# A change to a kernel

A Trainium2 kernel in raw Bass. Each change is traced through the code before it is run; then its result is given, and at the end why.

## The inputs

From the reference program:

~~~python
kernel_name = 'mk_conv_preact_d1_conv_nchw256_r2_d849b3'
_drawn_inputs = setup_inputs
def setup_inputs(seed: int=0):
    np.random.seed(seed)
    _w = jnp.asarray
    def _rec_inputs():
        import jax
        import jax.numpy as jnp
        _gk = jax.random.key(seed)
        x = -0.0002091 + 1 * jax.random.normal(jax.random.fold_in(_gk, 1), (32, 128, 56, 56), jnp.float32)
        return x
    x = _rec_inputs()
    def _L0_conv_setup():
        import jax, jax.numpy as jnp
        import numpy as np
        THRESHOLD = 0.05
        def _quantize(weight, Wp, Wn):
            max_val = jnp.max(jnp.abs(weight))
            safe_max = jnp.where(max_val > 0, max_val, jnp.ones_like(max_val))
            w_norm = jnp.where(max_val > 0, weight / safe_max, weight)
            delta = THRESHOLD * jnp.max(jnp.abs(w_norm))
            tern = jnp.where(w_norm > delta, 1.0, jnp.where(w_norm < -delta, -1.0, 0.0)).astype(weight.dtype)
            wq = jnp.where(tern > 0, Wp[0] * tern, jnp.where(tern < 0, Wn[0] * tern, tern))
            return wq
        key = jax.random.key(seed)
        k1, k2, k3 = jax.random.split(key, 3)
        x = jax.random.normal(k1, (32, 128, 56, 56), dtype=jnp.float32)
        weight = jax.random.normal(k2, (128, 128, 3, 3), dtype=jnp.float32) * 0.05
        bias = jax.random.normal(k3, (128,), dtype=jnp.float32) * 0.01
        Wp = jnp.ones((1,), dtype=jnp.float32)
        Wn = jnp.ones((1,), dtype=jnp.float32)
        return {'x': x, 'weight': weight, 'bias': bias, 'Wp': Wp, 'Wn': Wn}
    _L0_conv_all = _L0_conv_setup()
    _L0_conv_in = {k: v for k, v in _L0_conv_all.items() if k in ('weight', 'bias', 'Wp', 'Wn')}
    del _L0_conv_all
    return {'x': x, 'L0_conv_weight': _L0_conv_in['weight'], 'L0_conv_bias': _L0_conv_in['bias'], 'L0_conv_Wp': _L0_conv_in['Wp'], 'L0_conv_Wn': _L0_conv_in['Wn']}
def setup_inputs(seed=0):
    import zlib
    import numpy as np
    out = dict(_drawn_inputs(seed))
    spreads = {}
    factors = {'L0_conv_bias': 174.019}
    for name, (base, spread) in spreads.items():
        noise = np.random.default_rng([zlib.crc32(name.encode()), seed]).standard_normal(out[name].shape)
        drawn = base * np.exp(spread * noise) if base else spread * noise
        out[name] = jnp.asarray(drawn.astype(out[name].dtype))
    for name, factor in factors.items():
        out[name] = (out[name] * factor).astype(out[name].dtype)
    return out
~~~

## The kernel

This version passes the check below. Parts that the changes do not touch are left out, as marked.

~~~python
from contextlib import ExitStack
import concourse.bass as bass
from concourse import mybir
P = 128
GROUPS = 32
EPS = 1e-5
THRESHOLD = 0.05
NORM_SCALE = 256.0
X_BUFS = 4
HALVES = 2
C, D, A, B = range(4)
EVEN, ODD = range(2)
BANKS = 4
VAR_COL, MEAN_COL = 510, 511
# ... lines 15 to 20 stand in the diff
F32 = mybir.dt.float32
I32 = mybir.dt.int32
AX_X = mybir.AxisListType.X
def conv_preact_kernel(nc, x, weight, bias, wp, wn, out):
    N_IMG, CH, H, W = x.shape
    TAPS = 3
    PAIRS = H // 2
    ROWS = PAIRS // HALVES
    COLS = ROWS * W
# ... lines 30 to 32 left out
    assert CH == P and weight.shape == (P, P, TAPS, TAPS) and PAIRS % HALVES == 0
    assert N_IMG % X_BUFS == 0 and N_IMG >= 2 * X_BUFS
    assert PAIRS % BANKS == 0 and BANK_COLS <= VAR_COL and TAPS * P <= PSUM_BANK
    x_dram = x.rearrange("n c h w -> n c (h w)")
    out_dram = out.rearrange("n c h w -> n c (h w)")
    with ExitStack() as ctx:
        def sb(name, shape, dt=F32):
            return ctx.enter_context(nc.sbuf_tensor(name, shape, dt))
        def sem(name):
            return ctx.enter_context(nc.semaphore(name))
        x_sb = [sb(f"x{b}", [P, H, W]) for b in range(X_BUFS)]
        plane = [sb(f"plane{j}", [P, PAIRS, W]) for j in range(4)]
        parts = sb("parts", [P, 2, 4, 2, PAIRS, W], F16)
        c_sb = sb("c_sb", [P, BANKS, BANK_ROWS, W])
        d_sb = sb("d_sb", [P, BANKS, BANK_ROWS, W])
        y_sb = [sb(f"y{b}", [P, H, W]) for b in range(2)]
        junk = sb("junk", [P, H * W], F16)
# ... lines 50 to 60 stand in the diff
        w_consts = sb("w_consts", [P, 8])
        bias_sb = sb("bias_sb", [P, 1])
        wp_sb = sb("wp_sb", [P, 1])
        wn_sb = sb("wn_sb", [P, 1])
        equal = sb("equal", [P, 1])
        differ = sb("differ", [1, 1], I32)
        no_bias = sb("no_bias", [P, 1])
# ... lines 68 to 73 stand in the diff
        std = sb("std", [P, X_BUFS])
        rstd0 = sb("rstd0", [P, X_BUFS])
        newton = sb("newton", [P, X_BUFS])
        norm_scale = sb("norm_scale", [P, X_BUFS])
        even_ps = ctx.enter_context(nc.psum_tensor("even_rows", [P, BANKS * PSUM_BANK], F32))
        odd_ps = ctx.enter_context(nc.psum_tensor("odd_rows", [P, BANKS * PSUM_BANK], F32))
        STATS_BANK = (BANKS - 1) * PSUM_BANK
        var_ps = odd_ps[:, STATS_BANK + VAR_COL:STATS_BANK + VAR_COL + 1]
        mean_ps = odd_ps[:, STATS_BANK + MEAN_COL:STATS_BANK + MEAN_COL + 1]
        def product_ps(odd, b0=0, b1=BANKS):
            banks = (odd_ps if odd else even_ps)[:].rearrange("p (b c) -> p b c", c=PSUM_BANK)
            return banks[:, b0:b1, 0:BANK_COLS].rearrange("p b (r w) -> p b r w", w=W)
        x_loaded = [sem(f"x_loaded{b}") for b in range(X_BUFS)]
        prev_loaded = [sem(f"prev_loaded{b}") for b in range(X_BUFS)]
        residual_added = [[sem(f"residual_added{b}_{h}") for h in range(HALVES)] for b in range(2)]
        y_stored = [[sem(f"y_stored{b}_{h}") for h in range(HALVES)] for b in range(2)]
        w_loaded = sem("w_loaded")
        scalars_loaded = sem("scalars_loaded")
# ... lines 92 to 103 stand in the diff
        mean_summed = sem("mean_summed")
        negmean_ready = sem("negmean_ready")
        sumsq_ready = sem("sumsq_ready")
        var_summed = sem("var_summed")
        var_ready = sem("var_ready")
        std_ready = sem("std_ready")
        rstd_ready = sem("rstd_ready")
        newton_ready = sem("newton_ready")
        scale_of_x_ready = sem("scale_of_x_ready")
        edges_ready = sem("edges_ready")
        plane_ready = [sem(f"plane_ready{j}") for j in range(4)]
        hi_ready = [sem(f"hi_ready{j}") for j in range(4)]
        lo_ready = [sem(f"lo_ready{j}") for j in range(4)]
        product_done = [sem(f"product_done{j}") for j in range(4)]
        c_ready = sem("c_ready")
        d_ready = sem("d_ready")
        even_done = sem("even_done")
        last_residual = sem("last_residual")
        odd_done = sem("odd_done")
        def wait(eng, s, value):
            if not (isinstance(value, int) and value <= 0):
                eng.wait_ge(s, value)
        class Image:
            def __init__(self, q, j):
                self.buf = j % X_BUFS
                self.turn = q + j // X_BUFS
                self.pair = j % 2
                self.q, self.j = q, j
            def count(self, per=1, plus=0):
                return self.q * (per * X_BUFS) + (self.j * per + plus)
            def pair_turns(self, per, plus=0):
                return self.q * (per * X_BUFS // 2) + (self.j // 2 * per + plus)
            def half(self, h, per=1, plus=0):
                return self.count(HALVES * per, h * per + plus)
        def slots(p, eng, emit):
            q0 = p * N_IMG // X_BUFS
            def edge_slot(k):
                emit(*[Image(q0, k + d) if 0 <= k + d < N_IMG else None for d in range(-1, 3)])
            for k in range(-1, 2):
                edge_slot(k)
            with eng.Fori(q0, q0 + N_IMG // X_BUFS - 1) as q:
                for j in range(2, X_BUFS + 2):
# ... lines 146 to 166 stand in the diff
                def in_dram(t, img, h):
# ... lines 168 to 176 stand in the diff
                        sp.wait_ge(odd_done, img.half(h, 1, 1))
                    else:
                        sp.wait_ge(residual_added[img.pair][h], residuals(img, 16))
                    sp.dma_start(in_dram(out_dram, img, h), half_of(y_sb[img.pair], h)).then_inc(y_stored[img.pair][h], 16)
                def load_first_output(img):
                    for s in plane_ready + [edges_ready, sumsq_ready]:
                        sp.wait_ge(s, img.count(plus=1))
                    for h in range(HALVES):
# ... lines 185 to 192 stand in the diff
                    if prev:
                        store(prev, 0, last=not now)
                        store(prev, 1, last=not now)
                    if p and nxt:
                        load_first_output(nxt)
                slots(p, sp, emit)
                for b in range(2):
                    for h in range(HALVES):
                        sp.wait_ge(y_stored[b][h], (p + 1) * N_IMG // 2 * 16)
            run(0)
            sp.wait_ge(flag_ready, 1)
            with sp.If(sp.value_load(differ[0:1, 0:1], min_val=0, max_val=1) != 0):
                run(1)
        @block.gpsimd
# ... lines 207 to 230 stand in the diff
                def add_residual(img, h):
                    written = img.half(h, 1, 1)
# ... lines 233 to 239 stand in the diff
                        pool.wait_ge(prev_loaded[img.buf], loaded)
                    y, r = (t[:, 2 * ROWS * h:2 * ROWS * (h + 1), :].rearrange("p h w -> p (h w)")
                            for t in (y_sb[img.pair], x_sb[img.buf]))
                    pool.dma_start(y, r, accum_op=ALU.add).then_inc(residual_added[img.pair][h], 16)
                def add_last_residual(img, odd):
                    if p:
                        pool.wait_ge(prev_loaded[img.buf], (img.turn - N_IMG // X_BUFS) * 32 + 32)
                    t, ready = ((d_sb, d_ready), (c_sb, c_ready))[odd]
                    pool.wait_ge(ready, img.count(plus=1))
                    for h in range(HALVES):
                        half = t[:, 2 * h:2 * h + 2]
                        nc.gpsimd.tensor_tensor(half, half, rows_of(x_sb[img.buf], h, odd), ALU.add).then_inc(last_residual, 1)
                def emit(prev, now, nxt, far):
                    if nxt:
                        difference_b(nxt, after_c=now)
# ... lines 255 to 259 left out
                        add_last_residual(now, EVEN)
                slots(p, pool, emit)
            run(0)
            pool.wait_ge(flag_ready, 1)
            with pool.If(pool.value_load(differ[0:1, 0:1], min_val=0, max_val=1) != 0):
# ... lines 265 to 270 stand in the diff
                def copy_c(img):
                    if p == 0:
                        act.wait_ge(scale_ready, 1)
                        act.wait_ge(scalars_loaded, 48)
                    act.wait_ge(product_done[C], img.half(HALVES - 1, 1, 1))
                    wait(act, odd_done, img.half(0))
                    nc.scalar.activation(c_sb[:], product_ps(EVEN), ACT.Identity, bias=(no_bias if p else bias_sb)[:, 0:1],
                                         scale=out_scale[:, p, 0:1]).then_inc(c_ready, 1)
                def copy_d(img):
                    act.wait_ge(product_done[D], img.half(HALVES - 1, 1, 1))
                    wait(act, even_done, img.half(0))
                    nc.scalar.activation(d_sb[:], product_ps(ODD), ACT.Identity, bias=(no_bias if p else bias_sb)[:, 0:1],
                                         scale=out_scale[:, p, 1:2]).then_inc(d_ready, 1)
                def make_hi(img, j):
                    act.wait_ge(scale_of_x_ready, img.count(plus=1))
                    act.wait_ge(plane_ready[j], img.count(plus=1))
                    if j in (A, B):
                        act.wait_ge(edges_ready, img.count(plus=1))
                    wait(act, product_done[j], img.count(HALVES, -HALVES))
                    nc.scalar.activation(part(img, j, HI), plane[j][:], ACT.Copy,
                                         scale=norm_scale[:, b_slice(img)]).then_inc(hi_ready[j], 1)
                def sum_x(img):
                    act.wait_ge(x_loaded[img.buf], img.turn * 32 + 32)
# ... lines 294 to 299 stand in the diff
                    nc.scalar.activation(neg2mean[:, b], mean_ps, ACT.Copy, scale=2.0)
                    nc.scalar.activation(negmean[:, b], mean_ps, ACT.Copy).then_inc(negmean_ready, 1)
                def edges(img):
                    act.wait_ge(negmean_ready, img.count(plus=1))
                    for j in (A, B):
                        wait(act, lo_ready[j], img.count())
                    xs, bias = x_sb[img.buf], negmean[:, b_slice(img)]
                    nc.scalar.activation(plane[A][:, 0, :], xs[:, 1, :], ACT.Identity, bias=bias)
                    nc.scalar.activation(plane[B][:, PAIRS - 1, :], xs[:, H - 2, :], ACT.Identity,
                                         bias=bias).then_inc(edges_ready, 1)
                def sum_squares(img):
                    act.wait_ge(negmean_ready, img.count(plus=1))
                    act.wait_ge(sum_ready, img.count(plus=1))
                    nc.scalar.activation(junk[:], x_sb[img.buf][:].rearrange("p h w -> p (h w)"), ACT.Square,
                                         bias=negmean[:, b_slice(img)],
                                         accum_out=sums[:, img.buf, 0:1]).then_inc(sumsq_ready, 1)
                def root(img):
                    act.wait_ge(var_ready, img.count(plus=1))
                    nc.scalar.activation(std[:, b_slice(img)], neg_var[:, b_slice(img)], ACT.Sqrt,
                                         scale=-1.0).then_inc(std_ready, 1)
# ... lines 320 to 347 stand in the diff
                            take_mean(far)
                        if nxt:
                            make_hi(nxt, D)
                        if far:
                            sum_squares(far)
# ... lines 353 to 360 left out
        def _(dve):
            nc.vector.memset(no_bias[:], 0.0).then_inc(zero_ready, 1)
            steps = [0]
            def step(ins):
                steps[0] += 1
                ins.then_inc(w_step, 1)
                dve.wait_ge(w_step, steps[0])
            dve.wait_ge(w_loaded, 16)
            pos = w_pos[:].rearrange("p c h w -> p (c h w)")
            neg = w_neg[:].rearrange("p c h w -> p (c h w)")
            nc.vector.tensor_reduce(w_absmax[:], w_raw, AX_X, ALU.max, apply_absolute_value=True).then_inc(w_max_local, 1)
            dve.wait_ge(scalars_loaded, 48)
            nc.vector.tensor_tensor(differ[:], wp_sb[0:1, :], wn_sb[0:1, :], ALU.not_equal).then_inc(flag_ready, 1)
            nc.vector.tensor_scalar(out_scale[:, 0, 0:1], wp_sb[:], 1.0 / NORM_SCALE, None, ALU.mult)
            nc.vector.tensor_scalar(out_scale[:, 0, 1:2], wp_sb[:], -1.0 / NORM_SCALE, None, ALU.mult)
# ... lines 376 to 382 stand in the diff
            step(nc.vector.reciprocal(col[2], col[1]))
            nc.vector.tensor_scalar(w_raw, w_raw, col[2], None, ALU.mult)
# ... lines 385 to 402 stand in the diff
                        wait(dve, product_done[j], p * N_IMG * HALVES)
                        dve.wait_ge(w_turned, 4 * p + j + 1)
                        nc.vector.tensor_copy(w_lhsT[:, j].rearrange("p k c -> p (k c)"), turned_ps(j)).then_inc(w_ready, 1)
                def plane_free(img, j):
                    dve.wait_ge(x_loaded[img.buf], img.turn * 32 + 32)
                    wait(dve, lo_ready[j], img.count())
                def make_c(img):
                    dve.wait_ge(negmean_ready, img.count(plus=1))
                    plane_free(img, C)
                    xs = x_sb[img.buf]
                    nc.vector.scalar_tensor_tensor(plane[C][:], xs[:, 0:H:2, :], neg2mean[:, b_slice(img)],
                                                   xs[:, 1:H:2, :], ALU.add, ALU.add).then_inc(plane_ready[C], 1)
                def make_d(img):
                    plane_free(img, D)
                    xs = x_sb[img.buf]
                    nc.vector.tensor_tensor(plane[D][:], xs[:, 1:H:2, :], xs[:, 0:H:2, :],
                                            ALU.subtract).then_inc(plane_ready[D], 1)
                def make_a(img):
                    plane_free(img, A)
                    odd = x_sb[img.buf][:, 1:H:2, :]
                    nc.vector.tensor_tensor(plane[A][:, 1:, :], odd[:, 1:, :], odd[:, 0:PAIRS - 1, :],
                                            ALU.subtract).then_inc(plane_ready[A], 1)
                def variance(img, after_mean=None):
                    dve.wait_ge(var_summed, img.count(plus=1))
                    if after_mean:
                        dve.wait_ge(mean_summed, after_mean.count(plus=1))
                    by = (NORM_SCALE / 2) ** -2
                    nc.vector.tensor_scalar(neg_var[:, b_slice(img)], var_ps, by, -EPS * by,
                                            ALU.mult, ALU.add).then_inc(var_ready, 1)
                def first_rstd(img):
                    b = b_slice(img)
                    dve.wait_ge(std_ready, img.count(plus=1))
                    nc.vector.reciprocal(rstd0[:, b], std[:, b]).then_inc(rstd_ready, 1)
                def newton_factor(img):
                    b = b_slice(img)
                    dve.wait_ge(rstd_ready, img.count(plus=1))
                    nc.vector.tensor_scalar(newton[:, b], rstd0[:, b], rstd0[:, b], neg_var[:, b],
                                            ALU.mult, ALU.mult).then_inc(newton_ready, 1)
                def scale_of_x(img):
                    b = b_slice(img)
                    dve.wait_ge(newton_ready, img.count(plus=1))
                    nc.vector.tensor_scalar(norm_scale[:, b], newton[:, b], 3.0, rstd0[:, b],
                                            ALU.add, ALU.mult).then_inc(scale_of_x_ready, 1)
                def make_lo(img, j):
# ... lines 447 to 452 stand in the diff
                    dve.wait_ge(ready, img.count(plus=1))
                    if last:
                        dve.wait_ge(last_residual, 2 * HALVES * p + h + (1 if odd else 1 + HALVES))
                    wait(dve, y_stored[img.pair][h], img.pair_turns(16))
                    nc.vector.scalar_tensor_tensor(rows_of(y_sb[img.pair], h, odd), product_ps(odd, 2 * h, 2 * h + 2),
                                                   out_scale[:, p, 0:1], other[:, 2 * h:2 * h + 2],
# ... lines 459 to 485 stand in the diff
                            first_rstd(nxt)
                            newton_factor(nxt)
                            scale_of_x(nxt)
                        make_lo(nxt, C)
                    if now:
                        for odd in (EVEN, ODD):
# ... lines 492 to 516 stand in the diff
                                     skip_group_check=not start).then_inc(mean_summed, 1)
                def sum_var(img, start):
                    pe.wait_ge(sumsq_ready, img.count(plus=1))
                    nc.tensor.matmul(var_ps, group_mean[:], sums[:, img.buf, 0:1], start=start, stop=True,
                                     skip_group_check=not start).then_inc(var_summed, 1)
                def multiply(img, prod, b):
                    odd = prod in (D, B)
                    for kw, which in ((1, HI), (0, HI), (0, LO), (2, HI), (2, LO), (1, LO)):
                        to, of = max(1 - kw, 0), max(kw - 1, 0)
                        n = W - abs(kw - 1)
                        ins = nc.tensor.matmul(product_ps(odd, b, b + 1)[:, 0, :, to:to + n], w_lhsT[:, prod, kw, :],
                                               part(img, prod, which)[:, b * BANK_ROWS:(b + 1) * BANK_ROWS, of:of + n],
                                               start=(kw, which) == (1, HI) and prod in (C, D), stop=(kw, which) == (1, LO),
                                               skip_group_check=prod in (A, B))
                    if b % 2:
                        ins.then_inc(product_done[prod], 1)
                def emit(prev, now, nxt, far):
                    first_slot, second_slot = not now and not prev, now and not prev
# ... lines 535 to 552 stand in the diff
                        wait(pe, odd_done, now.half(0))
                        if second_slot:
                            pe.wait_ge(var_ready, now.count(plus=1))
                            sum_mean(nxt, start=True)
                        elif nxt:
                            sum_var(nxt, start=True)
                        pe.wait_ge(lo_ready[D], now.count(plus=1))
                        multiply(now, D, 0)
                        multiply(now, D, 1)
                        multiply(now, D, 2)
                        if second_slot:
                            pe.wait_ge(negmean_ready, nxt.count(plus=1))
                        elif nxt:
                            pe.wait_ge(var_ready, nxt.count(plus=1))
                        multiply(now, D, 3)
                        pe.wait_ge(lo_ready[A], now.count(plus=1))
                        pe.wait_ge(c_ready, now.count(plus=1))
# ... lines 570 to 575 stand in the diff
                        if far:
                            sum_mean(far, start=False)
                        multiply(now, B, 0)
                        multiply(now, B, 1)
                        multiply(now, B, 2)
                        if second_slot:
                            pe.wait_ge(var_ready, nxt.count(plus=1))
                        if far:
# ... lines 584 to 590 stand in the diff
                run(1)
_INS = ['x', 'L0_conv_weight', 'L0_conv_bias', 'L0_conv_Wp', 'L0_conv_Wn']
def kernel(**inputs):
    import numpy as _np
    import concourse.bacc as _bacc
    from concourse import mybir as _mybir
# ... lines 597 to 608 left out
~~~

## The check

Each version is built for the chip and then run in the instruction-level simulator with its race detector on. The run must end, and the outputs must be finite and agree with the reference within bounds. A version can fail by a data race, a semaphore race, a deadlock, NaN or inf, wrong values, a read of memory that it has not written, or a refusal by the build. The simulator fills memory that was never written with NaN and refuses most reads of bytes that still belong to an earlier tile.

## Change 1, to the kernel above

~~~diff
--- before.py
+++ after.py
@@ -15,6 +15,7 @@
 HI, LO = range(2)
 PSUM_BANK = 512
 WARM_UP = 11
+TURNS = (0.5, -0.5, -1.0)
 ALU = mybir.AluOpType
 ACT = mybir.ActivationFunctionType
 F16 = mybir.dt.float16
@@ -50,11 +51,9 @@
         w_raw = y_sb[1][:].rearrange("p h w -> p (h w)")[:, 0:P * TAPS * TAPS]
         w_pos = sb("w_pos", [P, P, TAPS, TAPS], F16)
         w_neg = sb("w_neg", [P, P, TAPS, TAPS], F16)
-        w_sum = sb("w_sum", [P, TAPS, P], F16)
-        w_mid = sb("w_mid", [P, TAPS, P], F16)
-        w_comb = sb("w_comb", [P, 4, TAPS, P], F16)
         w_lhsT = sb("w_lhsT", [P, 4, TAPS, P], F16)
-        ident = sb("ident", [P, P], F16)
+        turn = sb("turn", [P, len(TURNS), P], F16)
+        ident = sb("ident", [P, P])
         group_mean = sb("group_mean", [P, P])
         w_absmax = sb("w_absmax", [P, 1])
         w_max = sb("w_max", [P, 1])
@@ -68,6 +67,7 @@
         root_of_zero = sb("root_of_zero", [P, 1])
         out_scale = sb("out_scale", [P, 2, 2])
         sums = sb("sums", [P, X_BUFS, 2])
+        first_sum = sb("first_sum", [P, 1])
         negmean = sb("negmean", [P, X_BUFS])
         neg2mean = sb("neg2mean", [P, X_BUFS])
         neg_var = sb("neg_var", [P, X_BUFS])
@@ -92,12 +92,15 @@
         consts_step = sem("consts_step")
         consts_ready = sem("consts_ready")
         w_max_local = sem("w_max_local")
-        w_max_ready = sem("w_max_ready")
+        w_max_turned = sem("w_max_turned")
+        half_x_loaded = sem("half_x_loaded")
+        half_hi_ready = sem("half_hi_ready")
+        half_lo_ready = sem("half_lo_ready")
         w_step = sem("w_step")
         flag_ready = sem("flag_ready")
         scale_ready = sem("scale_ready")
         zero_ready = sem("zero_ready")
-        w_comb_ready = sem("w_comb_ready")
+        w_ternary = sem("w_ternary")
         w_turned = sem("w_turned")
         w_ready = sem("w_ready")
         sum_ready = sem("sum_ready")
@@ -146,21 +149,20 @@
                     emit(*[Image(q, j + d) for d in range(-1, 3)])
             for k in range(N_IMG - X_BUFS + 2, N_IMG + 1):
                 edge_slot(k)
+        w_max_ps = odd_ps[:, PSUM_BANK:PSUM_BANK + P]
         def turned_ps(j):
             return even_ps[:, j * PSUM_BANK:j * PSUM_BANK + TAPS * P]
         def b_slice(img):
             return slice(img.buf, img.buf + 1)
         def part(img, j, which):
             return parts[:, img.pair, j, which]
+        def half_rows(t, h):
+            return t[:, h * ROWS:(h + 1) * ROWS, :]
         def rows_of(t, h, odd):
             return t[:].rearrange("p (b r o) w -> p b r o w", b=BANKS, o=2)[:, 2 * h:2 * h + 2, :, odd, :]
         block = ctx.enter_context(nc.Block())
         @block.sync
         def _(sp):
-            sp.dma_start(w_raw, weight.rearrange("o i h w -> o (i h w)")).then_inc(w_loaded, 16)
-            sp.dma_start(bias_sb[:], bias.rearrange("(c a) -> c a", a=1)).then_inc(scalars_loaded, 16)
-            sp.dma_start(wp_sb[:], wp.rearrange("(a b) -> a b", a=1).broadcast_to([P, 1])).then_inc(scalars_loaded, 16)
-            sp.dma_start(wn_sb[:], wn.rearrange("(a b) -> a b", a=1).broadcast_to([P, 1])).then_inc(scalars_loaded, 16)
             def run(p):
                 def half_of(t, h):
                     return t[:, 2 * ROWS * h:2 * ROWS * (h + 1), :].rearrange("p h w -> p (h w)")
@@ -168,9 +170,10 @@
                     return t[img.count(plus=-p * N_IMG)][:, h * 2 * COLS:(h + 1) * 2 * COLS]
                 def residuals(img, plus):
                     return img.pair_turns(16, plus - 16 * p * (img.pair == (N_IMG - 1) % 2))
-                def load(img, h):
+                def load(img, h, first=False):
                     wait(sp, residual_added[img.pair][h], residuals(img, 16 - 16 * (X_BUFS // 2)))
-                    sp.dma_start(half_of(x_sb[img.buf], h), in_dram(x_dram, img, h)).then_inc(x_loaded[img.buf], 16)
+                    loaded = half_x_loaded if first and h == 0 else x_loaded[img.buf]
+                    sp.dma_start(half_of(x_sb[img.buf], h), in_dram(x_dram, img, h)).then_inc(loaded, 16)
                 def store(img, h, last):
                     if last:
                         sp.wait_ge(even_done, img.half(h, 1, 1))
@@ -185,8 +188,8 @@
                         sp.dma_start(half_of(x_sb[img.buf], h), in_dram(out_dram, img, h)).then_inc(prev_loaded[img.buf], 16)
                 def emit(prev, now, nxt, far):
                     if nxt and not now:
-                        load(nxt, 0)
-                        load(nxt, 1)
+                        load(nxt, 0, first=True)
+                        load(nxt, 1, first=True)
                     if far:
                         load(far, 0)
                         load(far, 1)
@@ -207,24 +210,25 @@
         def _(pool):
             nc.gpsimd.memset(group_mean[:], -1.0 / GROUP_N).then_inc(consts_step, 1)
             nc.gpsimd.memset(ident[:], 0.0).then_inc(consts_step, 1)
-            pool.wait_ge(consts_step, 2)
+            nc.gpsimd.memset(turn[:], 0.0).then_inc(consts_step, 1)
+            pool.wait_ge(consts_step, 3)
             per = P // GROUPS
             g = group_mean[:].rearrange("p (g c) -> p g c", c=per)
             nc.gpsimd.affine_select(out=g, in_=g, compare_op=ALU.is_ge, fill=0.0, base=0,
                                     pattern=[[-per, GROUPS], [0, per]], channel_multiplier=1).then_inc(consts_step, 1)
             nc.gpsimd.affine_select(out=ident[:], in_=ident[:], compare_op=ALU.not_equal, fill=1.0, base=0,
                                     pattern=[[-1, P]], channel_multiplier=1).then_inc(consts_ready, 1)
-            pool.wait_ge(consts_step, 3)
+            pool.wait_ge(consts_step, 4)
             nc.gpsimd.affine_select(out=g, in_=g, compare_op=ALU.is_ge, fill=0.0, base=per - 1,
                                     pattern=[[per, GROUPS], [0, per]], channel_multiplier=-1).then_inc(consts_ready, 1)
-            pool.wait_ge(w_max_local, 1)
-            nc.gpsimd.partition_all_reduce(w_max[:], w_absmax[:], P, bass.bass_isa.ReduceOp.max).then_inc(w_max_ready, 1)
+            for i, by in enumerate(TURNS):
+                nc.gpsimd.affine_select(out=turn[:, i], in_=turn[:, i], compare_op=ALU.not_equal, fill=by, base=0,
+                                        pattern=[[-1, P]], channel_multiplier=1).then_inc(consts_ready, 1)
             def run(p):
                 def difference_b(img, after_c):
                     pool.wait_ge(x_loaded[img.buf], img.turn * 32 + 32)
                     wait(pool, lo_ready[B], img.count())
-                    if after_c:
-                        pool.wait_ge(lo_ready[C], img.count(plus=1))
+                    pool.wait_ge(lo_ready[C] if after_c else plane_ready[C], img.count(plus=1))
                     even = x_sb[img.buf][:, 0:H:2, :]
                     nc.gpsimd.tensor_tensor(plane[B][:, 0:PAIRS - 1, :], even[:, 0:PAIRS - 1, :], even[:, 1:, :],
                                             ALU.subtract).then_inc(plane_ready[B], 1)
@@ -233,7 +237,7 @@
                     loaded = (img.turn - N_IMG // X_BUFS) * 32 + 32
                     if not isinstance(written, int):
                         written, loaded = pool.to_reg(written), pool.to_reg(loaded)
-                    pool.wait_ge(consts_ready, 2)
+                    pool.wait_ge(consts_ready, 2 + len(TURNS))
                     pool.wait_ge(even_done, written)
                     pool.wait_ge(odd_done, written)
                     if p:
@@ -265,6 +269,10 @@
                 run(1)
         @block.scalar
         def _(act):
+            act.dma_start(w_raw, weight.rearrange("o i h w -> o (i h w)")).then_inc(w_loaded, 16)
+            act.dma_start(wp_sb[:], wp.rearrange("(a b) -> a b", a=1).broadcast_to([P, 1])).then_inc(scalars_loaded, 16)
+            act.dma_start(wn_sb[:], wn.rearrange("(a b) -> a b", a=1).broadcast_to([P, 1])).then_inc(scalars_loaded, 16)
+            act.dma_start(bias_sb[:], bias.rearrange("(c a) -> c a", a=1)).then_inc(scalars_loaded, 16)
             act.wait_ge(zero_ready, 1)
             nc.scalar.activation(root_of_zero[:], no_bias[:], ACT.Sqrt)
             def run(p):
@@ -294,6 +302,23 @@
                     wait(act, sumsq_ready, img.count())
                     nc.scalar.activation(junk[:], x_sb[img.buf][:].rearrange("p h w -> p (h w)"), ACT.Copy,
                                          accum_out=sums[:, img.buf, 1:2]).then_inc(sum_ready, 1)
+                def sum_first_x(img):
+                    act.wait_ge(half_x_loaded, 16 * (p + 1))
+                    wait(act, sumsq_ready, img.count())
+                    halves = [x_sb[img.buf][:, 2 * ROWS * h:2 * ROWS * (h + 1), :].rearrange("p h w -> p (h w)")
+                              for h in range(HALVES)]
+                    nc.scalar.activation(junk[:, 0:2 * COLS], halves[0], ACT.Copy,
+                                         accum_out=first_sum[:]).then_inc(x_loaded[img.buf], 16)
+                    act.wait_ge(x_loaded[img.buf], img.turn * 32 + 32)
+                    nc.scalar.activation(junk[:, 2 * COLS:4 * COLS], halves[1], ACT.Copy,
+                                         accum_out=sums[:, img.buf, 1:2]).then_inc(sum_ready, 1)
+                def make_first_hi(img):
+                    act.wait_ge(scale_of_x_ready, img.count(plus=1))
+                    act.wait_ge(plane_ready[C], img.count(plus=1))
+                    wait(act, product_done[C], img.count(HALVES, -HALVES))
+                    for h, ready in ((0, half_hi_ready), (1, hi_ready[C])):
+                        nc.scalar.activation(half_rows(part(img, C, HI), h), half_rows(plane[C], h), ACT.Copy,
+                                             scale=norm_scale[:, b_slice(img)]).then_inc(ready, 1)
                 def take_mean(img):
                     act.wait_ge(mean_summed, img.count(plus=1))
                     b = b_slice(img)
@@ -320,28 +345,30 @@
                 def emit(prev, now, nxt, far):
                     first_slot, second_slot = not now and not prev, now and not prev
                     if first_slot:
-                        sum_x(nxt)
+                        sum_first_x(nxt)
                         take_mean(nxt)
                         sum_squares(nxt)
                         edges(nxt)
+                        root(nxt)
+                        make_first_hi(nxt)
+                        make_hi(nxt, D)
                         sum_x(far)
-                        root(nxt)
-                        make_hi(nxt, C)
-                        make_hi(nxt, D)
                     if now:
                         make_hi(now, A)
                         make_hi(now, B)
                         if second_slot:
                             take_mean(nxt)
+                        copy_c(now)
+                        if second_slot:
                             sum_squares(nxt)
-                        copy_c(now)
                         if nxt and not second_slot:
                             root(nxt)
-                        if far:
+                        if far and not second_slot:
                             sum_x(far)
                         copy_d(now)
                         if second_slot:
                             root(nxt)
+                            sum_x(far)
                         if nxt:
                             make_hi(nxt, C)
                         if far:
@@ -376,7 +403,8 @@
             nc.vector.tensor_scalar(out_scale[:, 1, 0:1], wn_sb[:], -1.0 / NORM_SCALE, None, ALU.mult)
             nc.vector.tensor_scalar(out_scale[:, 1, 1:2], wn_sb[:], 1.0 / NORM_SCALE, None, ALU.mult).then_inc(scale_ready, 1)
             nc.vector.tensor_tensor(equal[:], wp_sb[:], wn_sb[:], ALU.is_equal)
-            dve.wait_ge(w_max_ready, 1)
+            dve.wait_ge(w_max_turned, 1)
+            step(nc.vector.tensor_reduce(w_max[:], w_max_ps, AX_X, ALU.max))
             col = [w_consts[:, i:i + 1] for i in range(6)]
             step(nc.vector.tensor_scalar(col[0], w_max[:], 0.0, None, ALU.is_equal))
             step(nc.vector.tensor_tensor(col[1], w_max[:], col[0], ALU.add))
@@ -385,18 +413,7 @@
             step(nc.vector.tensor_scalar(col[3], w_max[:], col[2], THRESHOLD, ALU.mult, ALU.mult))
             step(nc.vector.tensor_scalar(col[4], col[3], -1.0, None, ALU.mult))
             step(nc.vector.tensor_scalar(neg, w_raw, col[4], equal[:], ALU.is_lt, ALU.mult))
-            step(nc.vector.scalar_tensor_tensor(pos, w_raw, col[3], neg, ALU.is_gt, ALU.subtract))
-            nc.vector.tensor_scalar(neg, w_raw, col[4], None, ALU.is_lt)
-            def combine(p):
-                w = [(w_neg if p else w_pos)[:, :, kh, :].rearrange("p c k -> p k c") for kh in range(TAPS)]
-                wait(dve, w_turned, 4 * p)
-                step(nc.vector.tensor_tensor(w_sum[:], w[0], w[2], ALU.add))
-                step(nc.vector.tensor_scalar(w_sum[:], w_sum[:], 0.5, None, ALU.mult))
-                step(nc.vector.tensor_scalar(w_mid[:], w[1], 0.5, None, ALU.mult))
-                nc.vector.tensor_tensor(w_comb[:, C], w_sum[:], w_mid[:], ALU.add)
-                nc.vector.tensor_tensor(w_comb[:, D], w_mid[:], w_sum[:], ALU.subtract)
-                nc.vector.tensor_scalar(w_comb[:, A], w[0], -1.0, None, ALU.mult)
-                nc.vector.tensor_scalar(w_comb[:, B], w[2], -1.0, None, ALU.mult).then_inc(w_comb_ready, 1)
+            nc.vector.scalar_tensor_tensor(pos, w_raw, col[3], neg, ALU.is_gt, ALU.subtract).then_inc(w_ternary, 1)
             def run(p):
                 def turned_weights(js):
                     for j in js:
@@ -447,6 +464,15 @@
                     dve.wait_ge(hi_ready[j], img.count(plus=1))
                     nc.vector.scalar_tensor_tensor(part(img, j, LO), plane[j][:], norm_scale[:, b_slice(img)],
                                                    part(img, j, HI), ALU.mult, ALU.subtract).then_inc(lo_ready[j], 1)
+                def make_first_lo(img):
+                    for h, hi, lo in ((0, half_hi_ready, half_lo_ready), (1, hi_ready[C], lo_ready[C])):
+                        dve.wait_ge(hi, p + 1 if h == 0 else img.count(plus=1))
+                        nc.vector.scalar_tensor_tensor(half_rows(part(img, C, LO), h), half_rows(plane[C], h),
+                                                       norm_scale[:, b_slice(img)], half_rows(part(img, C, HI), h),
+                                                       ALU.mult, ALU.subtract).then_inc(lo, 1)
+                def negative_weights():
+                    dve.wait_ge(w_ternary, 1)
+                    nc.vector.tensor_scalar(neg, w_raw, col[4], None, ALU.is_lt).then_inc(w_ternary, 1)
                 def output_rows(img, h, odd, last=False):
                     prod, other, ready, done = ((A, d_sb, d_ready, even_done), (B, c_sb, c_ready, odd_done))[odd]
                     dve.wait_ge(product_done[prod], img.half(h, 1, 1))
@@ -459,27 +485,35 @@
                                                    ALU.mult, ALU.add).then_inc(done, 1)
                 def emit(prev, now, nxt, far):
                     first_slot, second_slot = not now and not prev, now and not prev
+                    if first_slot:
+                        make_d(nxt)
+                        make_c(nxt)
+                        turned_weights((C, D))
+                        variance(nxt)
+                        turned_weights((A,))
+                        first_rstd(nxt)
+                        newton_factor(nxt)
+                        scale_of_x(nxt)
+                        make_first_lo(nxt)
+                        turned_weights((B,))
+                        make_a(nxt)
                     if now:
                         make_lo(now, D)
                         if nxt and not second_slot:
                             variance(nxt)
                         make_lo(now, A)
-                    if nxt:
+                        if second_slot and p == 0:
+                            negative_weights()
+                    if now and nxt:
                         make_c(nxt)
-                    if first_slot:
-                        turned_weights((C, D))
-                        variance(nxt)
-                    if nxt:
                         make_d(nxt)
                         if not second_slot:
                             first_rstd(nxt)
                             newton_factor(nxt)
                             scale_of_x(nxt)
-                    if first_slot:
-                        turned_weights((A, B))
                     if now:
                         make_lo(now, B)
-                    if nxt:
+                    if now and nxt:
                         make_a(nxt)
                         if second_slot:
                             variance(nxt, after_mean=far)
@@ -492,25 +526,34 @@
                             for h in range(HALVES):
                                 output_rows(now, h, odd, last=not nxt)
                 slots(p, dve, emit)
-            combine(0)
             run(0)
             with dve.If(dve.value_load(differ[0:1, 0:1], min_val=0, max_val=1) != 0):
-                combine(1)
                 run(1)
         @block.tensor
         def _(pe):
             def run(p):
+                def turn_max():
+                    pe.wait_ge(w_max_local, 1)
+                    nc.tensor.transpose(w_max_ps, w_absmax[:].broadcast_to([P, P]), ident[:]).then_inc(w_max_turned, 1)
                 def turn_weights():
-                    pe.wait_ge(w_comb_ready, p + 1)
+                    pe.wait_ge(w_ternary, p + 1)
+                    taps = {C: ((0, 0), (1, 0), (2, 0)), D: ((0, 1), (1, 0), (2, 1)), A: ((0, 2),), B: ((2, 2),)}
                     for j in range(4):
                         for kw in range(TAPS):
-                            ins = nc.tensor.matmul(turned_ps(j)[:, kw * P:(kw + 1) * P], w_comb[:, j, kw, :], ident[:],
-                                                   start=True, stop=True)
+                            for n, (kh, t) in enumerate(taps[j]):
+                                ins = nc.tensor.matmul(turned_ps(j)[:, kw * P:(kw + 1) * P],
+                                                       (w_neg if p else w_pos)[:, :, kh, kw], turn[:, t],
+                                                       start=n == 0, stop=n == len(taps[j]) - 1)
                         ins.then_inc(w_turned, 1)
                 def warm_up():
                     for _ in range(WARM_UP):
-                        nc.tensor.matmul(odd_ps[:, 0:TAPS * P], ident[:],
-                                         w_comb[:, C].rearrange("p k c -> p (k c)"), start=True, stop=True)
+                        nc.tensor.matmul(odd_ps[:, 0:TAPS * P], turn[:, 0],
+                                         turn[:].rearrange("p k c -> p (k c)"), start=True, stop=True)
+                def sum_first_mean(img):
+                    pe.wait_ge(sum_ready, img.count(plus=1))
+                    nc.tensor.matmul(mean_ps, group_mean[:], first_sum[:], start=True, stop=False)
+                    nc.tensor.matmul(mean_ps, group_mean[:], sums[:, img.buf, 1:2], start=False,
+                                     stop=True).then_inc(mean_summed, 1)
                 def sum_mean(img, start):
                     pe.wait_ge(sum_ready, img.count(plus=1))
                     nc.tensor.matmul(mean_ps, group_mean[:], sums[:, img.buf, 1:2], start=start, stop=True,
@@ -535,18 +578,25 @@
                     if first_slot:
                         wait(pe, odd_done, nxt.half(0))
                         wait(pe, even_done, nxt.half(0))
-                        sum_mean(nxt, start=True)
+                        if p == 0:
+                            turn_max()
+                        sum_first_mean(nxt)
                         turn_weights()
                         pe.wait_ge(negmean_ready, nxt.count(plus=1))
                         sum_var(nxt, start=True)
                         warm_up()
                     if second_slot:
-                        pe.wait_ge(w_ready, 4 * p + 4)
+                        pe.wait_ge(w_ready, 4 * p + 3)
                     if now:
-                        pe.wait_ge(lo_ready[C], now.count(plus=1))
+                        if second_slot:
+                            pe.wait_ge(half_lo_ready, p + 1)
+                        else:
+                            pe.wait_ge(lo_ready[C], now.count(plus=1))
                         wait(pe, even_done, now.half(0, 1, -1))
                         multiply(now, C, 0)
                         multiply(now, C, 1)
+                        if second_slot:
+                            pe.wait_ge(lo_ready[C], now.count(plus=1))
                         wait(pe, even_done, now.half(0))
                         multiply(now, C, 2)
                         multiply(now, C, 3)
@@ -570,6 +620,8 @@
                         for b in range(BANKS):
                             multiply(now, A, b)
                         pe.wait_ge(lo_ready[B], now.count(plus=1))
+                        if second_slot:
+                            pe.wait_ge(w_ready, 4 * p + 4)
                         pe.wait_ge(d_ready, now.count(plus=1))
                         if second_slot:
                             sum_var(nxt, start=False)
@@ -584,7 +636,7 @@
                             pe.wait_ge(negmean_ready, far.count(plus=1))
                         multiply(now, B, 3)
                 slots(p, pe, emit)
-            pe.wait_ge(consts_ready, 2)
+            pe.wait_ge(consts_ready, 2 + len(TURNS))
             run(0)
             pe.wait_ge(flag_ready, 1)
             with pe.If(pe.value_load(differ[0:1, 0:1], min_val=0, max_val=1) != 0):
~~~

### Trace

1. The diff, hunk by hunk.
- `TURNS` is added. `w_sum`, `w_mid` and `w_comb` go, `turn` [P,3,P] fp16 arrives, and `ident` becomes fp32.
- `first_sum` [P,1] is new.
- Semaphores `w_max_turned`, `half_x_loaded`, `half_hi_ready`, `half_lo_ready` and `w_ternary` are new.
- `w_max_ps` is odd bank 1, columns 512 to 639. `half_rows` is new.
- Weight and scalar loads move from sync to scalar. The first image's half 0 increments `half_x_loaded`.
- Pool builds `turn` and drops the all-reduce. `consts_ready` targets become 5, and `difference_b` always waits.
- Scalar gains `sum_first_x` and `make_first_hi`, and both early slots are reordered.
- Vector reduces `w_max_ps`, drops `combine`, adds `make_first_lo` and `negative_weights`, and splits `turned_weights` into (C,D), (A), (B).
- Tensor gains `turn_max`, the multi-tap turn and `sum_first_mean`. The second slot waits `w_ready` 4p+3, then 4p+4 before B.

2. Constants. Pool makes three memsets, then waits `consts_step` 3. The first group select makes it 4, and the second group select waits 4. `consts_ready` gets ident 1, group 1 and turn 3, which is 5 = 2 + len(TURNS). Tensor waits 5 before `run(0)`, so `turn`, `ident` and `group_mean` are written before their first read.

3. Does `x_loaded[0]` reach 32 too early? For image 0 the half 1 DMA gives 16 and the activation in `sum_first_x` gives 16. Neither alone meets 32, and the activation follows `half_x_loaded` 16. So 32 means that both halves landed. In run 1, `half_x_loaded` must be 32 = 16*(1+1), from one such load in each run. This closes by the totals.

4. Maximum. Vector reduces `w_raw` into `w_absmax` and increments `w_max_local`. Tensor waits 1, transposes a [128,128] broadcast of it with fp32 `ident` into fp32 PSUM, and increments `w_max_turned`. Vector waits that before the reduce. The Trainium skill lists VectorE as able to read PSUM, and says a transpose writes the input dtype uncast. Warm-up writes odd bank 0 only, so bank 1 is undisturbed. D's first write to odd bank 1 follows `half_lo_ready`, later on vector than the reduce.

5. Weights. C taps are 0.5(w0+w1+w2), D taps are 0.5*w1-0.5*(w0+w2), A is -w0 and B is -w2, which matches the removed `combine`. Each kw group is finished before the next begins, so its `start` cannot clear an open sum. `negative_weights` waits `w_ternary` 1 before overwriting `neg`. It reads `w_raw`, an alias of `y_sb[1]`, before image 1's outputs on the same engine. Run 1's turn needs `w_ternary` 2.

6. `junk` and the sums. The two first activations write disjoint columns of `junk`. `sum_squares(0)` waits `sum_ready` 1, and `sum_x(1)` waits `sumsq_ready` 1. `first_sum` is covered for tensor by `sum_ready`, because scalar's wait for `x_loaded` 32 includes the first activation's increment. This closes.

7. PSUM reuse of the turned weights. `turned_ps(j)` is `even_ps[:, j * PSUM_BANK:...]`, and with `C, D, A, B = range(4)` B lies in even bank 3, columns 1536 to 1919. Vector in the first slot runs `turned_weights((A,))`, giving `w_ready` 3, then `make_first_lo(nxt)`, giving `half_lo_ready` 1 and `lo_ready[C]` 1. Only then does `turned_weights((B,))` copy even bank 3, giving `w_ready` 4.

8. Which tensor write touches that bank next? Slot 0 (now=0) waits `w_ready` 3, then `half_lo_ready` 1, and issues C,0 and C,1 into even banks 0 and 1. Then it waits `lo_ready[C]` 1 and issues C,2 and C,3. `multiply(now, C, 3)` writes even bank 3, columns 1536 to 1927 (BANK_COLS = 7*56 = 392). `wait(pe, even_done, now.half(0))` is value 0 in run 0 and vanishes.

9. Does anything put the B copy before C,3? The newest vector instruction tensor has observed is the second `make_first_lo`, whose `lo_ready[C]` increment precedes the copy in vector's order. The only wait covering the copy, `pe.wait_ge(w_ready, 4 * p + 4)`, stands before product B, long after C,3. The former wait for 4 before product C did cover it. So the vector read and the tensor write of even bank 3 are unordered. The Trainium skill on PSUM calls for a semaphore guard per bank and quadrant between engines. The six matmuls of C,2 probably give the copy time, but time is not an order.

10. Slot 0 on scalar now runs `copy_d(0)`, `root(1)`, `sum_x(2)`. `root(1)` waits `var_ready` 2. Vector's `variance(nxt, after_mean=far)` supplies it after `mean_summed` 3. The third `mean_summed` is `sum_mean(far)` on tensor, waiting `sum_ready` 3. That comes only from `sum_x(2)`, queued behind `root(1)`. The counts before are `sum_ready` 2 (images 0 and 1), `mean_summed` 2 and `var_ready` 1.

11. Can another increment break the ring? `variance(0)` gives only `var_ready` 1, and the other `variance` call excludes the second slot. So scalar, vector and tensor stall there on every schedule. Formerly `sum_x(far)` stood before `root(nxt)`.

12. Remaining places. `make_first_hi` and `make_first_lo` pair up half by half. `difference_b(0)` waits `plane_ready[C]` 1, which vector gives without needing plane B. `make_d` before `make_c` needs only x. No further fault shows.

13. Forecast: two faults stand. The unordered pair on even bank 3 lies at product C of image 0. The ring forms at the end of the same slot, after product A and before product B. Both are independent of the data. The race is met earlier in the run, so a detector that goes by ordering should report it first. If it judged only by overlap in time, the stall would be the result.

Verdict before the run: it fails with a data race (chance of passing: 2 in 100).

### Result

The version failed with a data race.

~~~text
PsumBankConflict: PSUM bank conflict (core 0): PE WRITE(even_rows) and the earlier DVE READ(even_rows) both use PSUM bank 3, partitions 0-31, and nothing orders them: the earlier instruction is DVE instruction #29 and engine PE is only synchronized with DVE instructions through #28.
Prior Instruction I-1603 : DVE TensorCopy wait:S[w_turned]>=4 out=[dt.float16@w_lhsT_set+1152:[[1536, 128], [1, 384]]] in=[dt.float32@even_rows_set+1536:[[2048, 128], [1, 384]]]  update:S[w_ready]++1
Current Instruction I-2454 :  PE Matmult out=[dt.float32@even_rows_set+1536:[[2048, 128], [1, 392]]] in=[dt.float16@parts_set+1176:[[25088, 128], [1, 392]], dt.float16@w_lhsT_set+128:[[1536, 128], [1, 128]]] start_tensor_calc=True stop_tensor_calc=False tile_size=(128, 128) tile_position=(0, 0) 
~~~

## Trying a fix

Steps 7 to 9 found this fault: DVE instruction #29 is the B `tensor_copy` in `turned_weights((B,))`, reading from column 1536, and the PE matmul is `multiply(now, C, 3)`. PE knows DVE only through #28. The `w_ready` wait must precede it; the ring of steps 10 and 11 is mended too.

~~~diff
--- before.py
+++ after.py
@@ -368,6 +368,6 @@
                         copy_d(now)
                         if second_slot:
+                            sum_x(far)
                             root(nxt)
-                            sum_x(far)
                         if nxt:
                             make_hi(nxt, C)
@@ -600,4 +600,6 @@
                         wait(pe, even_done, now.half(0))
                         multiply(now, C, 2)
+                        if second_slot:
+                            pe.wait_ge(w_ready, 4 * p + 4)
                         multiply(now, C, 3)
                         wait(pe, odd_done, now.half(0))
@@ -621,6 +623,4 @@
                             multiply(now, A, b)
                         pe.wait_ge(lo_ready[B], now.count(plus=1))
-                        if second_slot:
-                            pe.wait_ge(w_ready, 4 * p + 4)
                         pe.wait_ge(d_ready, now.count(plus=1))
                         if second_slot:
~~~

The moved wait puts the B copy before `multiply(now, C, 3)` and still covers product B. The copy needs only the four earlier turns, so no ring arises. With `sum_x(far)` ahead of `root(nxt)`, `sum_ready` 3 gives `mean_summed` 3, then `var_ready` 2; `sum_x(2)` needs only its load and `sumsq_ready` 2, already issued. No count or space changes. A fault later in the image loop remains the main risk. Chance of passing: 87 in 100.

The patched version passed the check.

The run confirms that the patched version passes the check; it was not run on a chip. The patch cures the race and gives up only the overlap of B's copy with C,3 and with the `sum_mean(nxt, start=True)` that follows it. No run tested the scalar hunk alone. "must precede it" is too strong: running the copy before `make_first_lo(nxt)` would order it too. "needs only the four earlier turns" holds in run 0; run 1 also waits for `product_done[B]` 64.

## Why change 1 failed

The deciding rule is the race detector's ordering check. It agrees with the Trainium skill's PSUM page: guard PSUM by bank and quadrant with a semaphore. Before the change, the wait for `4 * p + 4` ahead of product C covered all four copies. That page says that overlapping access gives a collision error and bad data; whether C,2 leaves the copy time to finish on a chip is unsettled.

The trace in hindsight. The forecast was right: steps 7 to 9 decided the result. Step 9 is false in "The only wait covering the copy": `pe.wait_ge(lo_ready[D], now.count(plus=1))` before D,0 also covers it, since vector issues `make_lo(now, D)` after the copy. It too stands after C,3, so the finding holds.

The ring of steps 10 and 11 recounts correctly, but the run stopped before it, so no run showed that deadlock. The patched version lacks it, because `sum_x(far)` again stands before `root(nxt)` in the second slot. Step 8 took `BANK_COLS` from left-out lines, and the 392 in the printed message agrees with it.

To carry over. When one wait for a whole group of PSUM evacuations is lowered to let work start early, list the bank each later evacuation still reads and find the wait before the first matmul that writes that bank.
